# A change to a kernel

A Trainium2 kernel in raw Bass. Each change is traced through the code before it is run; then its result is given, and at the end why.

## The inputs

From the reference program:

~~~python
kernel_name = 'mk_decoder_preln_d1_seqx_r4_f050b2'
~~~

The reference program's inputs, by name, type and shape:

~~~text
x: float32 [2, 512, 1024]
ctx_4096: float32 [2, 1024, 1024]
L0_attn_w_in: float32 [2568, 1024]
L0_attn_conv_w: float32 [1536, 4]
L0_attn_conv_b: float32 [1536]
L0_attn_A_log: float32 [8]
L0_attn_D: float32 [8]
L0_attn_dt_bias: float32 [8]
L0_attn_w_out: float32 [1024, 1024]
L0_attn_ln1_w: float32 [1024]
L0_attn_ln2_w: float32 [1024]
L0_attn_gate_w: float32 [3584, 1024]
L0_attn_up_w: float32 [3584, 1024]
L0_attn_down_w: float32 [1024, 3584]
L0_xattn_x1_scale: float32 [1]
L0_xattn_x1_zp: float32 [1]
L0_xattn_x2_scale: float32 [1]
L0_xattn_x2_zp: float32 [1]
L0_ffn_w1: float32 [3584, 1024]
L0_ffn_mean_w1: float32 [3584, 1024]
L0_ffn_w2: float32 [1024, 3584]
L0_ffn_mean_w2: float32 [1024, 3584]
L0_ffn_w3: float32 [3584, 1024]
L0_ffn_mean_w3: float32 [3584, 1024]
~~~

## The kernel

This version passes the check below. Parts that the changes do not touch are left out, as marked.

~~~python
import numpy as np
import concourse.bass as bass
from concourse import mybir
F32 = mybir.dt.float32
F32R = mybir.dt.float32r
BF16 = mybir.dt.bfloat16
ALU = mybir.AluOpType
ACT = mybir.ActivationFunctionType
P = 128
BATCH, SEQ, DM = 2, 512, 1024
TOK = BATCH * SEQ
KT = DM // P
HEADS, GROUPS = 8, 2
# ... lines 14 to 17 left out
CONV_TILES = (2 * 256 + DM) // P
INTER = 3584
ITILES = INTER // P
EPS = 1e-5
MAGIC = 1.5 * 2 ** 23
# ... lines 23 to 25 left out
CTX_TILES = BATCH * KT
PAIRS = ITILES // 2
KH = KT // 2
H = 512
SC_PAIRS = PAIRS // 2
RING = 7
NG, ND = PAIRS * 14, 2 * 7 * SC_PAIRS
BASE_G = (0, NG + ND)
BASE_D = (NG, 2 * NG + ND)
W_END = (NG + ND, 2 * (NG + ND))
SUMMED = (1, 2, 4, 5)
# ... lines 37 to 40 left out
def step_of(w):
    m = 0 if w < W_END[0] else 1
    if w < BASE_D[m]:
        p, i = divmod(w - BASE_G[m], 14)
        return m, "g", p, i // 2, i % 2
    d, k = divmod(w - BASE_D[m], SC_PAIRS)
    return m, "d", d // 7, d % 7, k
WSUM = {}
for _w in range(W_END[1]):
    if step_of(_w)[3] in SUMMED:
# ... lines 51 to 63 left out
FORM_AT = {}
# ... lines 65 to 86 left out
FORM_WHAT = {n: what for what, n in FORM_NO.items()}
# ... lines 88 to 90 left out
        self.eng, self.sem, self.base, self.n = eng, sem, 0, 0
    def then(self, ins):
        ins.then_inc(self.sem, 1)
        self.n += 1
        self.eng.wait_ge(self.sem, self.base + self.n)
# ... lines 96 to 101 left out
def build(nc, x_t, ctx, w_mamba, w_dt, w_gu, w_dn, f_gu, f_dn, b_gu, b_dn, params, shapes_only,
          out_t, hs_spill, x_sum, x2_spill, q2_spill, u_spill, wd_spill):
    KB = 1024
    base = -(-nc.sbuf_base // 64) * 64
    def at(name, offset, shape, dt):
        return nc.alloc_sbuf_tensor_at(name, shape, dt, offset=base + offset)
# ... lines 108 to 123 left out
    xbc = at("conv_out", R0 + 32 * KB, [P, CONV_TILES, TOK], F32)
    W0 = 176 * KB
# ... lines 126 to 140 stand in the diff
    URA = at("inner_ring_a", 128 * KB, [P, 5, 2, H], F32R)
    URAf = at("inner_ring_a_f32", 128 * KB, [P, 5, 2, H], F32)
# ... lines 143 to 148 left out
    ctx_in = at("ctx_in", 192 * KB, [P, DM], F32)
    q2_out = at("q2_out", 196 * KB, [P, DM], BF16)
    rawF = (at("raw_even", 128 * KB, [P, 2, 4, H], F32), at("raw_odd", 96 * KB, [P, 2, 4, H], F32))
# ... lines 152 to 154 left out
    TX = (at("first_copy_a", 88 * KB, [P, 2, H], F32), at("first_copy_b", 120 * KB, [P, 2, H], F32))
    TU = (at("second_copy_a", 92 * KB, [P, 2, H], F32), at("second_copy_b", 124 * KB, [P, 2, H], F32))
# ... lines 157 to 163 stand in the diff
    def scr_u(j):
        return scr_r[:, j, :]
# ... lines 166 to 182 stand in the diff
        return 14 * group + 2 * k + member
    def d_tile(m, kind, k):
# ... lines 185 to 203 left out
    ones = small("ones", [P, P])
    ones_bf = small("ones_bf", [P, P], BF16)
# ... lines 206 to 216 left out
    coef3 = small("coeff_parts", [P, 4])
    coef = small("coeff", [P, 4])
    qc = small("quant_columns", [P, 8])
    colterm = small("column_terms", [P, CTX_TILES])
# ... lines 221 to 224 left out
    PA, PDT, PQ = PD + HEADS, PD + 2 * HEADS, PD + 3 * HEADS
    X1S, X1Z, X2S, X2Z = (par[:, PQ + i:PQ + i + 1] for i in range(4))
    RS1, RS2, S12, D1, D2, KDD, ZC1 = (qc[:, i:i + 1] for i in range(7))
    ps = [nc.alloc_psum_tensor(f"pair{i}", [P, TOK], F32) for i in range(4)]
    def bank(n):
        return ps[n // 2][:, (n % 2) * H:(n % 2 + 1) * H]
    BANK_A, BANK_C, BANK_B = (0, 2), (1, 3), (4, 5)
# ... lines 232 to 250 stand in the diff
    s_conv, s_silu = sem("conv_summed"), sem("conv_silu")
    s_dtm, s_dte, s_dts, s_csm, s_csx, s_exps = (sem(n) for n in ("dt_summed", "dt_exp_in", "dt_act", "cs_summed", "cs_exp_in", "cs_exp"))
# ... lines 253 to 259 left out
    s_zs = sem("z_silu")
# ... lines 261 to 267 stand in the diff
    s_pd, s_wsum, s_whi, s_wlo = sem("product_done"), sem("weight_sum"), sem("weight_hi"), sem("weight_lo")
# ... lines 269 to 276 stand in the diff
    s_dif, s_sign, s_form = sem("second_diff"), sem("second_sign"), sem("second_formed")
    s_sd, s_do_st = sem("down_raw_in"), sem("down_formed_stored")
    s_x1, s_u2, s_c5 = sem("first_copied"), sem("second_copied"), sem("fifth_copied")
# ... lines 280 to 282 left out
    s_ld = [[sem(f"down_in{g}_{k}") for k in range(SC_PAIRS)] for g in range(2)]
    s_xq = [sem(f"x_quarter_in{i}") for i in range(4)]
    s_do, s_x2, s_out = sem("down_taken"), sem("x2_stored"), sem("out_stored")
# ... lines 286 to 299 left out
    def _(sp):
# ... lines 301 to 341 left out
        def load_quarter(m, sc, kind, k):
            group = GROUP[kind][0]
            if kind < 4:
                j = 2 * (SC_PAIRS * sc + k) + kind % 2
                col = slice(H * (kind // 2), H * (kind // 2 + 1))
# ... lines 347 to 349 left out
            else:
                pair = SC_PAIRS * sc + k
                sp.wait_ge(s_uo[kind - 4], 16 * (m * PAIRS + pair + 1))
                src = u_spill[m * PAIRS + pair, kind - 4]
            sp.dma_start(d_tile(m, kind, k), src).then_inc(s_ld[group // 2][k], 16)
# ... lines 355 to 362 stand in the diff
                t = turn // 2
                sp.wait_ge(s_pd, gw(m, last, t, 1) + 1)
# ... lines 365 to 368 left out
        def down_loads(m):
            if m == 0:
# ... lines 371 to 377 stand in the diff
                sp.wait_ge(s_uo[i], 16 * PAIRS * (m + 1))
            sp.wait_ge(s_pr[2], PAIRS * (m + 1))
# ... lines 380 to 428 left out
        sp.wait_ge(s_wlo, W_END[0])
        sp.wait_ge(s_ulo, ND)
        for i in range(CTX_TILES):
            sp.wait_ge(s_q2o, 16 * (i + 1))
            sp.dma_start(q2[:, i, :], q2_spill[i]).then_inc(s_q2, 16)
        def load_second(p, x):
            if p >= 2:
                sp.wait_ge(s_wlo, gw(1, p - 2, 6, x) + 1)
            elif p == 1:
# ... lines 438 to 444 stand in the diff
            what = FORM_WHAT[f]
            if what[0] == "d":
# ... lines 447 to 480 left out
        for sc, t, quad in ((1, 1, 0), (1, 4, 3), (1, 5, 1), (1, 6, 2)):
# ... lines 482 to 486 left out
    def _(pool):
# ... lines 488 to 517 left out
        for m in range(2):
            for p in range(PAIRS):
                for turn in range(15):
# ... lines 521 to 531 left out
                        store_inner(m, p, 1)
# ... lines 533 to 541 stand in the diff
            for n, (w, a) in enumerate(((WH, a_hi), (WH, a_lo), (WL, a_hi))):
                for half in range(2):
# ... lines 544 to 562 left out
        def ones_mm(out, src, first, last):
            for half in range(2):
# ... lines 565 to 574 stand in the diff
        def head_mean(b):
            for j in range(KT // 2):
                pe.wait_ge(s_hpair, b * (KT // 2) + j + 1)
                ins = half_ones(ps[2], xbc[:, j, :], b, j == 0, j == KT // 2 - 1)
            ins.then_inc(s_hm, 1)
# ... lines 580 to 588 stand in the diff
                for n, (w, a) in enumerate(((WH, AH), (WH, AL), (WL, AH))):
                    ins = pe.matmul(ps[s][:, HALF[b]], w[:, s, k * P:(k + 1) * P], a[:, k, HALF[b]],
# ... lines 591 to 682 left out
        def product(w, m, p, t, x):
# ... lines 684 to 711 left out
            slot = w % RING
            for kk in range(KH):
# ... lines 714 to 720 stand in the diff
            ins.then_inc(s_pd, 1)
        def down_step(w, m, sc, t, k):
            pe.wait_ge(s_wlo, w + 1)
            u = w - BASE_D[m]
            pe.wait_ge(s_ulo, m * ND + u + 1)
            d = sc * 7 + t
            if k == 0:
                if d >= 2:
                    pe.wait_ge(s_do, 4 * (m * 14 + d - 1))
                elif d == 0:
                    pe.wait_ge(s_c12, 2 * PAIRS * (m + 1))
                else:
                    pe.wait_ge(s_gs, 4 * PAIRS * (m + 1))
                    pe.wait_ge(s_pr[2], PAIRS * (m + 1))
# ... lines 735 to 737 left out
            for q in range(KH):
                out = bank(4 * (d % 2) + q)
                col = slice(q * P, (q + 1) * P)
                for n, (wt, a) in enumerate(((WRH, ur_hi(us)), (WRH, ur_lo(us)), (WRL, ur_hi(us)))):
# ... lines 742 to 793 stand in the diff
        def weights_hi(n, slot):
# ... lines 795 to 797 left out
            act.activation(WH[:, slot, :], raw[:, slot, :], ACT.Copy).then_inc(s_hi, 1)
        def weights_hi_at(turn, per_turn, n0, slot):
# ... lines 800 to 811 stand in the diff
            own.then(act.activation(scr(4), scr(3), ACT.Ln))
            act.activation(scr(5), scr(4), ACT.Exp, scale=-0.5).then_inc(s_root, 1)
        def raw_in(m, p, x, j):
# ... lines 815 to 818 left out
            else:
                act.wait_ge(s_rc[p % 2][x], 16 * (p // 2 + 1))
        def weight_hi(w):
            m, stage, i, j, l = step_of(w)
# ... lines 823 to 867 left out
        def inner_hi(w):
# ... lines 869 to 892 left out
            else:
                act.wait_ge(s_wlo, BASE_D[m])
                if m == 0 and slot >= 5:
                    act.wait_ge(s_q2o, 16 * CTX_TILES)
# ... lines 897 to 900 left out
            act.activation(ur_hi(slot), src, ACT.Copy, scale=-1.0 if t == 2 else 1.0).then_inc(s_uhi, 1)
        def comb_hi(m, t):
# ... lines 903 to 912 stand in the diff
                act.wait_ge(s_c11, 2 * pp + 1)
                act.activation(G[m][:, 0, :], G[m][:, 0, :], ACT.Silu).then_inc(s_gs, 1)
            elif i == 9:
                act.wait_ge(s_c22, 2 * pp + 1)
                act.activation(G[m][:, 3, :], G[m][:, 3, :], ACT.Silu, scale=-1.0).then_inc(s_gs, 1)
# ... lines 918 to 924 left out
        def psum_copy(w):
            m, _, p, t, x = step_of(w)
# ... lines 927 to 956 left out
        def form_tile(f):
            what = FORM_WHAT[f]
            if what[0] == "d":
                return stage_d[:, :]
            return rawF[what[1] % 2][:, what[2], 2 * what[3]:2 * what[3] + 2, :].rearrange("p a h -> p (a h)")
        def form_sign(f):
# ... lines 963 to 969 stand in the diff
                if i < NG and i in (2, 4, 6, 8):
                    comb_hi(m, i // 2 + 2)
                if i + 5 > 6 and w + 5 < W_END[m]:
                    weight_hi(w + 5)
                    if i + 5 >= NG:
                        inner_hi(w + 5)
                if m == 0 and i - 1 in CF_AT:
                    coeff_abs(CF_AT[i - 1])
                if m == 1 and i - 1 in FORM_AT:
                    form_sign(FORM_AT[i - 1])
                if 1 <= i <= NG:
                    psum_copy(w - 1)
                if i < NG:
                    gate_out(m, i % 14, i // 14)
        act.sem_inc(s_z, 1)
        def head_squares(b, ks):
# ... lines 986 to 1029 left out
        with act.Fori(0, BATCH) as b:
            act.wait_ge(s_seq, b + 1)
            for c in range(CHUNKS):
# ... lines 1033 to 1036 left out
                for h in range(HEADS):
                    ins = act.activation(att[:, h, :], ps[1][:, h * P:(h + 1) * P], ACT.Exp,
                                         bias=cur[:, 1, c * HEADS + h:c * HEADS + h + 1])
# ... lines 1040 to 1050 left out
        act.activation(AH[:, KT - 1, :], xbc[:, 4 + KT - 1, :], ACT.Copy).then_inc(s_ah, 1)
        for o in range(KT):
# ... lines 1053 to 1058 left out
            if o >= 3:
                act.wait_ge(s_sqd, o - 2)
# ... lines 1061 to 1079 stand in the diff
        own = Steps(dve, s_dve)
        TT, TS, STT = dve.tensor_tensor, dve.tensor_scalar, dve.scalar_tensor_tensor
        def weights_lo(hi_count, slot, rslot):
            dve.wait_ge(s_hi, hi_count)
            TT(WL[:, slot, :], raw[:, rslot, :], WH[:, slot, :].bitcast(F32), ALU.subtract).then_inc(s_ready, 1)
        dve.memset(ones[:, :], 1.0).then_inc(s_const, 1)
        dve.memset(ones_bf[:, :], 1.0).then_inc(s_const, 1)
# ... lines 1087 to 1091 left out
        own.then(dve.tensor_copy(wdt_hl[:, :, 0, :], wdt[:, :, :]))
        own.then(TT(wdt_hl[:, :, 1, :], wdt[:, :, :], wdt_hl[:, :, 0, :].bitcast(F32), ALU.subtract))
# ... lines 1094 to 1109 stand in the diff
            own.then(STT(scr(4), scr(5), -0.5, scr(5), ALU.mult, ALU.mult))
            own.then(TT(scr(4), scr(4), scr(3), ALU.mult))
            own.then(STT(scr(5), scr(4), 1.5, scr(5), ALU.add, ALU.mult))
# ... lines 1113 to 1121 left out
        def var_done(e):
            dve.wait_ge(s_sqd, e * KT)
# ... lines 1124 to 1168 left out
        def inner_sum(w):
# ... lines 1170 to 1172 left out
            b11, b12, b21, b22 = (d_tile(m, n, k) for n in range(4, 8))
# ... lines 1174 to 1184 left out
        def inner_lo(w):
            m, _, sc, t, k = step_of(w)
            u = w - BASE_D[m]
            slot = u % RING
            dve.wait_ge(s_uhi, m * ND + u + 1)
            hi = ur_hi(slot).bitcast(F32)
            if t == 2:
                STT(ur_lo(slot), d_tile(m, 4, k), -1.0, hi, ALU.mult, ALU.subtract).then_inc(s_ulo, 1)
            else:
# ... lines 1194 to 1213 stand in the diff
                if kk < KH:
                    if t < 2:
                        make(m, ("b11", "b21")[t], kk)
                    elif t == 2:
# ... lines 1218 to 1232 stand in the diff
            m, _, p, t, x = step_of(w)
            pp = m * PAIRS + p
            g, tx, tu = G[m], TX[m][:, x, :], TU[m][:, x, :]
            if t == 1:
# ... lines 1237 to 1240 left out
                TT(g[:, 0, :] if x == 0 else tx, tx, bank(BANK_A[x]), ALU.add).then_inc(s_c11, 1)
# ... lines 1242 to 1269 left out
        def down_out(w):
            m, _, sc, t, k = step_of(w)
            if k < SC_PAIRS - 1:
                return
            d = m * 14 + sc * 7 + t
            for quad, op in {0: ((0, ALU.add),), 1: ((0, ALU.add),), 2: ((1, ALU.add),), 3: ((3, ALU.subtract),),
                             4: ((3, ALU.subtract),), 5: ((1, ALU.add),), 6: ((2, ALU.subtract),)}[t]:
                dve.wait_ge(s_xq[quad], 16 * (m + 1))
                if d % 14:
# ... lines 1279 to 1285 stand in the diff
            if c >= 1:
                dve.wait_ge(s_ab, c)
            TT(dif_ps[:, :], dif[:, c % 2, 0, :], dif[:, c % 2, 1, :], ALU.subtract).then_inc(s_cd, 1)
        def quantize(i):
            dve.wait_ge(s_ci, 16 * (i + 1))
            own.then(TS(ctx_in[:, :], ctx_in[:, :], RS2, X2Z, ALU.mult, ALU.add))
            own.then(TS(ctx_in[:, :], ctx_in[:, :], 0.0, 255.0, ALU.max, ALU.min))
            if i >= 1:
                dve.wait_ge(s_q2o, 16 * i)
            TS(q2_out[:, :], ctx_in[:, :], MAGIC, -(MAGIC + QMID), ALU.add, ALU.add).then_inc(s_qr, 1)
        def form_tile(f):
            what = FORM_WHAT[f]
# ... lines 1298 to 1300 left out
        def form_diff(f):
            what = FORM_WHAT[f]
# ... lines 1303 to 1309 stand in the diff
            what = FORM_WHAT[f]
# ... lines 1311 to 1322 stand in the diff
                if i < NG and i in (2, 4, 6, 8):
                    comb(m, i // 2 + 2)
                if 1 <= i <= NG:
                    gate_up_out(w - 1)
                elif i > NG:
                    down_out(w - 1)
                if i + 6 > 6 and w + 6 < W_END[m]:
                    if step_of(w + 6)[3] in SUMMED:
                        weight_sum(w + 6)
                    if w + 6 in USUM:
                        inner_sum(w + 6)
                if i + 5 > 6 and w + 5 < W_END[m]:
                    weight_lo(w + 5)
                    if i + 5 >= NG:
                        inner_lo(w + 5)
                if m == 0 and i in CF_AT:
                    coeff_diff(CF_AT[i])
                if m == 0 and i in CTX_AT:
                    quantize(CTX_AT[i])
                if m == 1 and i in FORM_AT:
                    form_diff(FORM_AT[i])
                if m == 1 and i - 1 in FORM_AT:
                    form_weight(FORM_AT[i - 1])
# ... lines 1346 to 1355 stand in the diff
                w = BASE_G[m] + n
# ... lines 1357 to 1360 left out
        def head_mean(b):
            dve.wait_ge(s_hm, b + 1)
            own.then(TS(scr_u(0)[:, HALF[b]], ps[2][:, HALF[b]], 1.0 / DM, None, ALU.mult))
        def head_centre(b, ks):
# ... lines 1365 to 1371 stand in the diff
                dve.wait_ge(s_x[b][j], 32)
                TT(xbc[:, j, HALF[b]], hs[:, 2 * j, HALF[b]], hs[:, 2 * j + 1, HALF[b]], ALU.add).then_inc(s_hpair, 1)
        def head_rsqrt(b):
            v, y, t = (scr_u(j)[:, HALF[b]] for j in (3, 5, 4))
            dve.wait_ge(s_hroot, b + 1)
# ... lines 1377 to 1527 left out
        add_square(KT - 1)
# ... lines 1529 to 1585 stand in the diff
    import concourse.bacc as _bacc
    from concourse.bass_utils import run_bass_kernel_spmd as _run
    f = {k: np.asarray(v) for k, v in inputs.items()}
    def rows(w):
        return w.reshape(-1, P, KT, P).transpose(0, 3, 2, 1).reshape(-1, P, BLK)
    def pairs(gate, up):
        tiles = np.stack([rows(gate), rows(up)], axis=1)
# ... lines 1593 to 1630 left out
    spills = {n: nc.dram_tensor(n, s, BF16 if n == "q2_spill" else F32, kind="Internal").ap() for n, s in shapes.items()}
# ... lines 1632 to 1635 left out
~~~

## The check

Each version is built for the chip and then run in the instruction-level simulator with its race detector on. The run must end, and the outputs must be finite and agree with the reference within bounds. A version can fail by a data race, a semaphore race, a deadlock, NaN or inf, wrong values, a read of memory that it has not written, or a refusal by the build. The simulator fills memory that was never written with NaN and refuses most reads of bytes that still belong to an earlier tile.

## Change 1, to the kernel above

~~~diff
--- before.py
+++ after.py
@@ -126,15 +126,13 @@
     raw = at("weights_raw", W0, [P, 2, BLK], F32)
     WH = at("weights_hi", W0 + 8 * KB, [P, 2, BLK], F32R)
     WL = at("weights_lo", W0 + 16 * KB, [P, 2, BLK], F32R)
-    TL = at("comb_lo", 0, [P, 7, KH, H], F32R)
-    TLf = at("comb_lo_f32", 0, [P, 7, KH, H], F32)
-    TH0 = at("comb_hi0", 56 * KB, [P, KH, H], F32R)
-    TH0f = at("comb_hi0_f32", 56 * KB, [P, KH, H], F32)
-    TH14 = (at("comb_hi14_a", 96 * KB, [P, 4, KH, H], F32R), at("comb_hi14_b", 64 * KB, [P, 4, KH, H], F32R))
-    TH14f = (at("comb_hi14_a_f32", 96 * KB, [P, 4, KH, H], F32), at("comb_hi14_b_f32", 64 * KB, [P, 4, KH, H], F32))
-    TH56 = at("comb_hi56", 176 * KB, [P, 2, KH, H], F32R)
-    TH56f = at("comb_hi56_f32", 176 * KB, [P, 2, KH, H], F32)
-    VA = at("comb_t2", 184 * KB, [P, KH, H], F32)
+    T_HI = ((56, 96, 104, 112, 120, 176, 184), (0, 16, 80, 48, 176, 184, 32))
+    T_LO = ((0, 8, 16, 24, 32, 40, 48), (8, 24, 88, 56, 72, 64, 40))
+    def combs(name, offsets, dt):
+        return [[at(f"{name}{m}{t}", o * KB, [P, KH, H], dt) for t, o in enumerate(row)] for m, row in enumerate(offsets)]
+    THr, THf = combs("comb_hi", T_HI, F32R), combs("comb_hi_f32_", T_HI, F32)
+    TLr, TLf = combs("comb_lo", T_LO, F32R), combs("comb_lo_f32_", T_LO, F32)
+    VA = (THf[0][6], THf[1][6])
     WRH = at("ring_hi", 148 * KB, [P, RING, H], F32R)
     WRL = at("ring_lo", 162 * KB, [P, RING, H], F32R)
     WRS = at("ring_sum", 162 * KB, [P, RING, H], F32)
@@ -157,7 +155,7 @@
     X = (at("x_mid", 64 * KB, [P, KT, TOK], F32), at("x_last", 96 * KB, [P, KT, TOK], F32))
     xm = X[0]
     xc = at("centred", 96 * KB, [P, KT, TOK], F32)
-    q1 = at("q1", 0, [P, KT, TOK], BF16)
+    q1 = [at(f"q1_{b}", 8 * b * KB, [P, KT, SEQ], BF16) for b in range(BATCH)]
     q2 = at("q2", 16 * KB, [P, CTX_TILES, DM], BF16)
     scr_c0 = at("scratch_c0", 48 * KB, [P, 4, TOK], F32)
     scr_c1 = at("scratch_c1", 176 * KB, [P, 4, TOK], F32)
@@ -166,17 +164,16 @@
     dt_rows = scr_r[0:2 * HEADS, 0, :]
     def scr_c(j):
         return scr_c0[:, j, :] if j < 4 else scr_c1[:, j - 4, :]
-    def TH(m, t):
-        return TH0[:, :, :] if t == 0 else TH14[m][:, t - 1, :, :] if t < 5 else TH56[:, t - 5, :, :]
+    def six(k):
+        k = k % 6
+        return scr_c((1, 2, 6)[k // 2])[:, HALF[k % 2]]
     def raw_tile(m, p, x, j):
         if m == 1:
             return rawF[p % 2][:, x, j, :]
         return rawA[:, x, j, :] if j < 2 else rawB[:, x, :] if j == 2 else rawC[:, p % 2, x, :]
     def spot(m, n):
         t, r = divmod(n, 8)
-        if r >= 4:
-            return TLf[:, t, r - 4, :]
-        return TH0f[:, r, :] if t == 0 else TH14f[m][:, t - 1, r, :] if t < 5 else TH56f[:, t - 5, r, :]
+        return THf[m][t][:, r, :] if r < 4 else TLf[m][t][:, r - 4, :]
     GROUP = {0: (0, 0), 4: (0, 1), 1: (1, 0), 6: (1, 1), 2: (2, 0), 3: (2, 1), 5: (3, 0), 7: (3, 1)}
     def home(kind, k):
         group, member = GROUP[kind]
@@ -232,19 +229,20 @@
     dif_ps = ps[3]
     HALF = (slice(0, H), slice(H, TOK))
     QROW, QCOL = (0, 0, KH, KH), (0, 1, 0, 1)
+    COL = ((HALF[1], HALF[0]), (HALF[0], HALF[1]))
     def sem(name):
         return nc.alloc_semaphore(name)
     s_par = sem("params_in")
     s_x = [[sem(f"x_pair_in{b}{j}") for j in range(KT // 2)] for b in range(BATCH)]
-    s_hm, s_hxc, s_hsq, s_hvar = sem("head_mean_summed"), sem("head_centred"), sem("head_squares"), sem("head_var_summed")
-    s_ht, s_hroot = sem("head_var_ready"), sem("head_root_ready")
+    s_hm, s_hxc, s_hsq, s_hvar = sem("norm_mean_summed"), sem("norm_centred"), sem("norm_squares"), sem("norm_var_summed")
+    s_ht, s_hroot = sem("norm_var_ready"), sem("norm_root_ready")
     s_ha, s_hah, s_hact = sem("head_act_value"), sem("head_act_hi"), sem("head_act_ready")
     s_raw = [sem(f"raw_in{i}") for i in range(2)]
     s_spill, s_reload = sem("hs_spilled"), sem("hs_reloaded")
     s_xcopy, s_xsum = sem("x_copied"), sem("x_sum_stored")
     s_const = sem("constants_ready")
     s_hi, s_ready, s_used = sem("weights_hi_ready"), sem("raw_consumed"), sem("block_used")
-    s_mean, s_xc, s_sq, s_sqd = sem("mean_summed"), sem("centred_ready"), sem("square_ready"), sem("square_used")
+    s_sq, s_sqd = sem("square_ready"), sem("square_used")
     s_t, s_root = sem("var_ready"), sem("root_ready")
     s_a, s_ah, s_act = sem("act_value"), sem("act_hi_ready"), sem("act_ready")
     s_hs, s_hfree = sem("hs_ready"), sem("h_region_free")
@@ -261,7 +259,8 @@
     s_h, s_xs = sem("h_tile_ready"), sem("x_tiles_summed")
     s_cd, s_ab = sem("coeff_diff"), sem("coeff_abs")
     s_cp, s_csumd = sem("coeff_parts_ready"), sem("coeff_summed")
-    s_q1, s_qa = sem("q1_ready"), sem("rounded")
+    s_v, s_relu, s_q1, s_qa = sem("scaled"), sem("clipped_below"), sem("q1_ready"), sem("rounded")
+    s_colt, s_rowt, s_x1c, s_x1r, s_psum = (sem(n) for n in ("column_terms", "row_terms", "x_with_column", "x_with_row", "pool_sum"))
     s_col, s_row, s_xo, s_xt = sem("column_sums"), sem("row_sums"), sem("ctx_product"), sem("ctx_taken")
     s_dve, s_act_own = sem("dve_steps"), sem("act_steps")
     s_tv, s_thi, s_tlo = sem("comb_value"), sem("comb_hi"), sem("comb_lo")
@@ -269,8 +268,7 @@
     s_usum, s_uhi, s_ulo = sem("inner_sum"), sem("inner_hi"), sem("inner_lo")
     s_ra = [sem(f"raw_a1_in{x}") for x in range(2)]
     s_rb = [sem(f"raw_a21_in{x}") for x in range(2)]
-    s_rc = [[sem(f"raw_a22_in{i}{x}") for x in range(2)] for i in range(2)]
-    s_rf = [[sem(f"raw_second_in{i}{x}") for x in range(2)] for i in range(2)]
+    s_rc = [[sem(f"raw_parity_in{i}{x}") for x in range(2)] for i in range(2)]
     s_cf = [sem(f"coeff_in{i}") for i in range(2)]
     s_ci, s_qr, s_q2o, s_q2 = sem("ctx_in"), sem("q2_rounded"), sem("q2_stored"), sem("q2_in")
     s_base = [sem(f"base_in{i}") for i in range(2)]
@@ -355,8 +353,8 @@
         def load_x_quarter(m, quad):
             src = (x_sum, x2_spill)[m]
             rows = slice(QROW[quad], QROW[quad] + KH)
-            sp.dma_start(X[m][:, rows, HALF[QCOL[quad]]],
-                         src[rows, :, HALF[QCOL[quad]]].rearrange("k p t -> p k t")).then_inc(s_xq[quad], 16)
+            sp.dma_start(X[m][:, rows, COL[m][QCOL[quad]]],
+                         src[rows, :, COL[m][QCOL[quad]]].rearrange("k p t -> p k t")).then_inc(s_xq[quad], 16)
         def first_down_loads(m, turn):
             last = PAIRS - 1
             if turn % 2 == 1:
@@ -371,7 +369,7 @@
                 sp.wait_ge(s_cd, CF_BLOCKS)
             else:
                 sp.wait_ge(s_wlo, gw(1, PAIRS - 1, 6, 1) + 1)
-                sp.wait_ge(s_x2, 16 * KT)
+                sp.wait_ge(s_x2, 32 * KT)
             load_x_quarter(m, 0)
             load_x_quarter(m, 1)
             for i in range(4):
@@ -438,7 +436,7 @@
                 sp.wait_ge(s_tv, ALL_MADE[1])
             else:
                 sp.wait_ge(s_pd, W_END[0])
-            sp.dma_start(rawF[p % 2][:, x, :, :], f_gu[p, x].rearrange("p (j h) -> p j h", j=4)).then_inc(s_rf[p % 2][x], 16)
+            sp.dma_start(rawF[p % 2][:, x, :, :], f_gu[p, x].rearrange("p (j h) -> p j h", j=4)).then_inc(s_rc[p % 2][x], 16)
         def load_base(f):
             if f >= 2:
                 sp.wait_ge(s_form, f - 1)
@@ -533,9 +531,21 @@
                     if turn == 14:
                         store_inner(m, p, 2)
             if m == 0:
-                for o in range(KT):
-                    pool.wait_ge(s_xt, o + 1)
-                    pool.dma_start(x2_spill[o], xm[:, o, :]).then_inc(s_x2, 16)
+                for b in range(BATCH):
+                    pool.wait_ge(s_rowt, b + 1)
+                    for o in range(KT):
+                        pool.wait_ge(s_x1c, b * KT + o + 1)
+                        tile = xm[:, o, HALF[b]]
+                        pool.tensor_tensor(tile, tile, scr_c(0)[:, HALF[b]], ALU.add).then_inc(s_x1r, 1)
+                    total = scr_c(7)[:, HALF[b]]
+                    for o in range(1, KT):
+                        pool.wait_ge(s_xt, b * KT + o + 1)
+                        if o >= 2:
+                            pool.wait_ge(s_psum, b * (KT - 1) + o - 1)
+                        ins = pool.tensor_tensor(total, xm[:, 0, HALF[b]] if o == 1 else total, xm[:, o, HALF[b]], ALU.add)
+                        ins.then_inc(s_psum, 1)
+                    for o in range(KT):
+                        pool.dma_start(x2_spill[o][:, HALF[b]], xm[:, o, HALF[b]]).then_inc(s_x2, 16)
     @blk.tensor
     def _(pe):
         def three(out, wi, wcol, a_hi, a_lo, first, last):
@@ -565,10 +575,6 @@
                 ins = pe.matmul(out[:, half * 512:(half + 1) * 512], ones[:, :],
                                 src[:, half * 512:(half + 1) * 512], start=first, stop=last)
             return ins
-        def var_sums(e, scr):
-            for k in range(KT):
-                pe.wait_ge(s_sq, (e - 1) * KT + k + 1)
-                ones_mm(ps[3], scr(1 + k % 2), k == 0, k == KT - 1).then_inc(s_sqd, 1)
         pe.sem_inc(s_stage, 1)
         def half_ones(out, src, b, first, last):
             return pe.matmul(out[:, HALF[b]], ones[:, :], src[:, HALF[b]], start=first, stop=last)
@@ -580,9 +586,7 @@
         def head_var(b, ks):
             for k in ks:
                 pe.wait_ge(s_hsq, b * KT + k + 1)
-                ins = half_ones(ps[3], xbc[:, 4 + k, :], b, k == 0, k == KT - 1)
-                if k == KT - 1:
-                    ins.then_inc(s_hvar, 1)
+                half_ones(ps[3], xbc[:, 4 + k, :], b, k == 0, k == KT - 1).then_inc(s_hvar, 1)
         def first_half(k, b):
             pe.wait_ge(s_hact, b * KT + k + 1)
             for s in range(2):
@@ -714,7 +718,7 @@
                 if p == 0 and x == 0:
                     pe.wait_ge(s_tlo, (m * 7 + t) * KH + kk + 1)
                 col = slice(kk * P, (kk + 1) * P)
-                hi, lo = TH(m, t)[:, kk, :], TL[:, t, kk, :]
+                hi, lo = THr[m][t][:, kk, :], TLr[m][t][:, kk, :]
                 for n, (wt, a) in enumerate(((WRH, hi), (WRH, lo), (WRL, hi))):
                     ins = pe.matmul(out, wt[:, slot, col], a, start=t in (0, 1, 3) and kk == 0 and n == 0,
                                     stop=kk == KH - 1 and n == 2, skip_group_check=True)
@@ -742,52 +746,74 @@
                     ins = pe.matmul(out, wt[:, slot, col], a, start=t in (0, 1, 3) and k == 0 and n == 0,
                                     stop=k == SC_PAIRS - 1 and n == 2, skip_group_check=True)
             ins.then_inc(s_pd, 1)
-        def feed_forward(m):
-            for w in range(BASE_G[m], W_END[m]):
-                _, stage, i, j, l = step_of(w)
+        def feed_forward(first, last):
+            for w in range(first, last):
+                m, stage, i, j, l = step_of(w)
                 if stage == "g":
                     product(w, m, i, j, l)
                 else:
                     down_step(w, m, i, j, l)
-        feed_forward(0)
-        pe.wait_ge(s_xs, 1)
-        ones_mm(ps[0], scr_c(7), True, True).then_inc(s_mean, 1)
-        pe.wait_ge(s_cp, 1)
-        pe.matmul(ps[2][:, 0:4], ones[:, :], coef3[:, :], start=True, stop=True).then_inc(s_csumd, 1)
-        var_sums(2, scr_c)
-        pe.wait_ge(s_q2, 16 * CTX_TILES)
-        for b in range(BATCH):
+        def ctx_mean(e, out, done):
+            b = e % 2
+            pe.wait_ge(*done)
+            pe.matmul(out, ones[:, :], scr_c(7)[:, HALF[b]], start=True, stop=True).then_inc(s_hm, 1)
+        def ctx_var(e, out):
+            for k in range(KT):
+                pe.wait_ge(s_hsq, KT * e + k + 1)
+                pe.matmul(out, ones[:, :], six(k), start=k == 0, stop=k == KT - 1).then_inc(s_hvar, 1)
+        def column_sums(b, out):
+            pe.wait_ge(s_q2, 16 * KT * (b + 1))
             for o in range(KT):
                 for k in range(KT):
-                    ins = pe.matmul(ps[2][:, 512 + b * KT + o:513 + b * KT + o], q2[:, b * KT + k, o * P:(o + 1) * P],
-                                    ones_bf[:, 0:1], start=k == 0, stop=k == KT - 1)
-        ins.then_inc(s_col, 1)
-        def ctx_mm(o, k):
-            for b in range(BATCH):
-                ins = pe.matmul(ps[o % 2][:, b * SEQ:(b + 1) * SEQ], q2[:, b * KT + k, o * P:(o + 1) * P],
-                                q1[:, k, b * SEQ:(b + 1) * SEQ], start=k == 0, stop=k == KT - 1)
-            return ins
-        pe.wait_ge(s_root, 3)
-        for k in range(KT):
-            pe.wait_ge(s_q1, k + 1)
-            for half in range(2):
-                ins = pe.matmul(ps[3][:, half * 512:(half + 1) * 512], ones_bf[:, :], q1[:, k, half * 512:(half + 1) * 512],
-                                start=k == 0, stop=k == KT - 1)
-            if k == KT - 1:
-                ins.then_inc(s_row, 1)
-            for o in range(2):
-                ins = ctx_mm(o, k)
-                if k == KT - 1:
-                    ins.then_inc(s_xo, 1)
-        for o in range(2, KT):
-            pe.wait_ge(s_xt, o - 1)
+                    ins = pe.matmul(out[:, o:o + 1], q2[:, b * KT + k, o * P:(o + 1) * P], ones_bf[:, 0:1],
+                                    start=k == 0, stop=k == KT - 1)
+            ins.then_inc(s_col, 1)
+        def row_sums(b, out):
             for k in range(KT):
-                ins = ctx_mm(o, k)
-            ins.then_inc(s_xo, 1)
-        pe.wait_ge(s_xs, 2)
-        ones_mm(ps[2], scr_c(7), True, True).then_inc(s_mean, 1)
-        var_sums(3, scr_c)
-        feed_forward(1)
+                ins = pe.matmul(out, ones_bf[:, :], q1[b][:, k, :], start=k == 0, stop=k == KT - 1)
+            ins.then_inc(s_row, 1)
+        def ctx_mm(b, o, k):
+            return pe.matmul(bank(o % KH), q2[:, b * KT + k, o * P:(o + 1) * P], q1[b][:, k, :], start=k == 0, stop=k == KT - 1)
+        def ctx_first(b):
+            for k in range(KT):
+                pe.wait_ge(s_q1, b * KT + k + 1)
+                for o in range(KH):
+                    ins = ctx_mm(b, o, k)
+                    if k == KT - 1:
+                        ins.then_inc(s_xo, 1)
+        def ctx_second(b):
+            for o in range(KH, KT):
+                pe.wait_ge(s_xt, b * KT + o - KH + 1)
+                for k in range(KT):
+                    ins = ctx_mm(b, o, k)
+                ins.then_inc(s_xo, 1)
+        feed_forward(BASE_G[0], W_END[0] - 4)
+        ctx_mean(2, bank(0), (s_xs, 1))
+        pe.wait_ge(s_cp, 1)
+        pe.matmul(bank(2)[:, 0:4], ones[:, :], coef3[:, :], start=True, stop=True).then_inc(s_csumd, 1)
+        feed_forward(W_END[0] - 4, W_END[0] - 3)
+        ctx_var(2, bank(1))
+        column_sums(0, bank(3))
+        feed_forward(W_END[0] - 3, W_END[0])
+        pe.wait_ge(s_ht, 3)
+        pe.wait_ge(s_colt, 1)
+        ctx_first(0)
+        pe.wait_ge(s_do, 4 * 14)
+        row_sums(0, bank(4))
+        ctx_mean(3, bank(7), (s_xs, 2))
+        ctx_var(3, bank(6))
+        ctx_second(0)
+        column_sums(1, bank(5))
+        pe.wait_ge(s_xt, KT)
+        ctx_first(1)
+        ctx_mean(4, bank(7), (s_psum, KT - 1))
+        row_sums(1, bank(4))
+        ctx_var(4, bank(6))
+        ctx_second(1)
+        ctx_mean(5, bank(7), (s_psum, 2 * (KT - 1)))
+        feed_forward(BASE_G[1], BASE_G[1] + 2)
+        ctx_var(5, bank(6))
+        feed_forward(BASE_G[1] + 2, W_END[1])
     @blk.scalar
     def _(act):
         own = Steps(act, s_act_own)
@@ -800,12 +826,6 @@
             act.wait_ge(s_raw[slot], turn * (8 * per_turn) + 16 * (n0 // 2 + 1))
             act.wait_ge(s_used, turn * per_turn + (n0 - 1))
             act.activation(WH[:, slot, :], raw[:, slot, :], ACT.Copy).then_inc(s_hi, 1)
-        def squares(e, src, scr, ready, count):
-            for k in range(KT):
-                act.wait_ge(ready, count + k + 1)
-                if (e - 1) * KT + k >= 2:
-                    act.wait_ge(s_sqd, (e - 1) * KT + k - 1)
-                act.activation(scr(1 + k % 2), src[:, k, :], ACT.Square).then_inc(s_sq, 1)
         def root(n, scr):
             act.preload_act_table_set("natural_log_exp_and_others")
             act.wait_ge(s_t, n)
@@ -903,10 +923,8 @@
             name = ("b11", "b21", "t2", "t1", "t3", "b22", "t4")[t]
             for kk in range(KH):
                 act.wait_ge(s_tv, N_MAKE[m, name, kk])
-                if m == 1 and t == 1 and kk == 0:
-                    act.wait_ge(s_x2, 16 * KT)
-                src = VA[:, kk, :] if t in (0, 2) else TLf[:, (0, 6, 0, 3, 4, 5, 6)[t], kk, :]
-                act.activation(TH(m, t)[:, kk, :], src, ACT.Copy, scale=-1.0 if t == 2 else 1.0).then_inc(s_thi, 1)
+                src = (VA[m] if t in (0, 2) else TLf[m][(0, 6, 0, 3, 4, 5, 6)[t]])[:, kk, :]
+                act.activation(THr[m][t][:, kk, :], src, ACT.Copy, scale=-1.0 if t == 2 else 1.0).then_inc(s_thi, 1)
         def gate_out(m, i, p):
             pp = m * PAIRS + p
             if i == 3:
@@ -963,7 +981,7 @@
             act.wait_ge(s_dif, f + 1)
             act.activation(form_tile(f), form_tile(f), ACT.Sign).then_inc(s_sign, 1)
         def feed_forward(m):
-            for t in range(3):
+            for t in range(0 if m == 0 else 2, 3):
                 comb_hi(m, t)
             for w in range(BASE_G[m], W_END[m]):
                 i = w - BASE_G[m]
@@ -1061,19 +1079,53 @@
             act.activation(scr_u(1 + o % 2 if o else 7), hres[:, o, :], ACT.Square).then_inc(s_sq, 1)
         root(2, scr_u)
         feed_forward(0)
-        squares(2, xc, scr_c, s_xc, 0)
+        def ctx_squares(e):
+            for k in range(KT):
+                act.wait_ge(s_hxc, KT * e + k + 1)
+                if k >= 6:
+                    act.wait_ge(s_hvar, KT * e + k - 5)
+                act.activation(six(k), xc[:, k, HALF[e % 2]], ACT.Square).then_inc(s_hsq, 1)
+        def ctx_root(e):
+            col = HALF[e % 2]
+            act.preload_act_table_set("natural_log_exp_and_others")
+            act.wait_ge(s_ht, e + 1)
+            own.then(act.activation(scr_c(4)[:, col], scr_c(3)[:, col], ACT.Ln))
+            act.activation(scr_c(5)[:, col], scr_c(4)[:, col], ACT.Exp, scale=-0.5).then_inc(s_hroot, 1)
+        def ctx_round(b):
+            for k in range(KT + 2):
+                if k < KT:
+                    act.wait_ge(s_v, b * KT + k + 1)
+                    act.activation(six(k), six(k), ACT.Relu, bias=X1Z).then_inc(s_relu, 1)
+                if k >= 2:
+                    act.wait_ge(s_qa, b * KT + k - 1)
+                    act.activation(q1[b][:, k - 2, :], six(k - 2), ACT.Identity, bias=ZC1).then_inc(s_q1, 1)
+        def ctx_columns(b):
+            act.wait_ge(s_colt, b + 1)
+            for o in range(KT):
+                tile = xm[:, o, HALF[b]]
+                act.activation(tile, tile, ACT.Identity, bias=colterm[:, b * KT + o:b * KT + o + 1]).then_inc(s_x1c, 1)
+        ctx_squares(2)
+        ctx_root(2)
+        ctx_round(0)
+        ctx_columns(0)
+        ctx_squares(3)
         form_sign(0)
         form_sign(1)
-        root(3, scr_c)
-        for k in range(KT):
-            act.wait_ge(s_qa, k + 1)
-            act.activation(q1[:, k, :], scr_c(6 + k % 2), ACT.Identity, bias=ZC1).then_inc(s_q1, 1)
+        ctx_root(3)
+        ctx_round(1)
+        ctx_squares(4)
+        ctx_columns(1)
+        for w in range(4):
+            weight_hi(BASE_G[1] + w)
+        ctx_root(4)
         form_sign(2)
         form_sign(3)
-        squares(3, xc, scr_c, s_xc, KT)
-        for w in range(7):
+        comb_hi(1, 0)
+        comb_hi(1, 1)
+        ctx_squares(5)
+        for w in range(4, RING):
             weight_hi(BASE_G[1] + w)
-        root(4, scr_c)
+        ctx_root(5)
         feed_forward(1)
     @blk.vector
     def _(dve):
@@ -1094,16 +1146,14 @@
         dve.memset(coef3[:, :], 0.0)
         dve.reciprocal(RS1, X1S)
         dve.reciprocal(RS2, X2S)
-        TT(S12, X1S, X2S, ALU.mult)
+        own.then(TT(S12, X1S, X2S, ALU.mult))
         TS(D1, X1Z, -1.0, QMID, ALU.mult, ALU.add)
         own.then(TS(D2, X2Z, -1.0, QMID, ALU.mult, ALU.add))
         dve.memset(ZC1, -(MAGIC + QMID))
         own.then(TS(KDD, D1, D2, float(DM), ALU.mult, ALU.mult))
-        def centre(e, psum, src, dst, scr):
-            dve.wait_ge(s_mean, e)
-            own.then(TS(scr(0), psum[:, :], 1.0 / DM, None, ALU.mult))
-            for k in range(KT):
-                TT(dst[:, k, :], src[:, k, :], scr(0), ALU.subtract).then_inc(s_xc, 1)
+        own.then(TT(KDD, KDD, S12, ALU.mult))
+        own.then(TT(D1, D1, S12, ALU.mult))
+        own.then(TT(D2, D2, S12, ALU.mult))
         def rsqrt(n, scr, scale, bias):
             TS(scr(3), ps[3][:, :], scale, bias, ALU.mult, ALU.add).then_inc(s_t, 1)
             dve.wait_ge(s_root, n)
@@ -1194,20 +1244,20 @@
                 src = ur_sum(slot) if t in (3, 6) else d_tile(m, {0: 4, 1: 6, 4: 5, 5: 7}[t], k)
                 TT(ur_lo(slot), src, hi, ALU.subtract).then_inc(s_ulo, 1)
         def make(m, name, kk):
-            dst = {"b11": VA[:, kk, :], "b21": TLf[:, 6, kk, :], "b22": TLf[:, 5, kk, :], "b12": TLf[:, 4, kk, :]}[name]
+            dst = {"b11": VA[m], "b21": TLf[m][6], "b22": TLf[m][5], "b12": TLf[m][4]}[name][:, kk, :]
             k = kk if name in ("b11", "b12") else KH + kk
-            half = HALF[0] if name in ("b11", "b21") else HALF[1]
+            half = COL[m][0 if name in ("b11", "b21") else 1]
             if m == 0:
                 STT(dst, hres[:, k, half], par[:, PL2 + k:PL2 + k + 1], scr_u(5)[:, half], ALU.mult, ALU.mult).then_inc(s_tv, 1)
             else:
                 TT(dst, xc[:, k, half], scr_c(5)[:, half], ALU.mult).then_inc(s_tv, 1)
         def comb_lo(m, t, kk):
             dve.wait_ge(s_thi, (m * 7 + t) * KH + kk + 1)
-            dst, hi = TL[:, t, kk, :], TH(m, t)[:, kk, :].bitcast(F32)
+            dst, hi = TLr[m][t][:, kk, :], THr[m][t][:, kk, :].bitcast(F32)
             if t == 2:
-                STT(dst, VA[:, kk, :], -1.0, hi, ALU.mult, ALU.subtract).then_inc(s_tlo, 1)
-            else:
-                src = VA[:, kk, :] if t == 0 else TLf[:, 6 if t == 1 else t, kk, :]
+                STT(dst, VA[m][:, kk, :], -1.0, hi, ALU.mult, ALU.subtract).then_inc(s_tlo, 1)
+            else:
+                src = (VA[m] if t == 0 else TLf[m][6 if t == 1 else t])[:, kk, :]
                 TT(dst, src, hi, ALU.subtract).then_inc(s_tlo, 1)
         def comb(m, t):
             for kk in range(KH + 1):
@@ -1218,15 +1268,15 @@
                         make(m, "b22", kk)
                         make(m, "b12", kk)
                         dve.wait_ge(s_tv, N_MAKE[m, "b12", kk])
-                        TT(TLf[:, 4, kk, :], TLf[:, 5, kk, :], TLf[:, 4, kk, :], ALU.subtract).then_inc(s_tv, 1)
+                        TT(TLf[m][4][:, kk, :], TLf[m][5][:, kk, :], TLf[m][4][:, kk, :], ALU.subtract).then_inc(s_tv, 1)
                         dve.wait_ge(s_tv, N_MAKE[m, "t3", kk])
-                        TT(VA[:, kk, :], TLf[:, 4, kk, :], VA[:, kk, :], ALU.add).then_inc(s_tv, 1)
+                        TT(VA[m][:, kk, :], TLf[m][4][:, kk, :], VA[m][:, kk, :], ALU.add).then_inc(s_tv, 1)
                     elif t == 3:
                         dve.wait_ge(s_tv, N_MAKE[m, "t2", kk])
-                        TT(TLf[:, 3, kk, :], VA[:, kk, :], TLf[:, 5, kk, :], ALU.subtract).then_inc(s_tv, 1)
+                        TT(TLf[m][3][:, kk, :], VA[m][:, kk, :], TLf[m][5][:, kk, :], ALU.subtract).then_inc(s_tv, 1)
                     elif t == 6:
                         dve.wait_ge(s_tv, N_MAKE[m, "t2", kk])
-                        TT(TLf[:, 6, kk, :], VA[:, kk, :], TLf[:, 6, kk, :], ALU.subtract).then_inc(s_tv, 1)
+                        TT(TLf[m][6][:, kk, :], VA[m][:, kk, :], TLf[m][6][:, kk, :], ALU.subtract).then_inc(s_tv, 1)
                 if kk >= 1:
                     comb_lo(m, t, kk - 1)
         def gate_up_out(w):
@@ -1279,7 +1329,7 @@
                     dve.wait_ge(s_do, 4 * d)
                 dve.wait_ge(s_pd, w + 1)
                 for q in range(KH):
-                    tile = X[m][:, QROW[quad] + q, HALF[QCOL[quad]]]
+                    tile = X[m][:, QROW[quad] + q, COL[m][QCOL[quad]]]
                     TT(tile, tile, bank(4 * ((sc * 7 + t) % 2) + q), op).then_inc(s_do, 1)
         def coeff_diff(c):
             dve.wait_ge(s_cf[c % 2], 32 * (c // 2 + 1))
@@ -1303,7 +1353,7 @@
             if what[0] == "d":
                 dve.wait_ge(s_sd, 16 * (what[1] + 1))
             else:
-                dve.wait_ge(s_rf[what[1] % 2][what[2]], 16 * (what[1] // 2 + 1))
+                dve.wait_ge(s_rc[what[1] % 2][what[2]], 16 * (PAIRS // 2 + what[1] // 2 + 1))
             dve.wait_ge(s_base[f % 2], 16 * (f // 2 + 1))
             TT(form_tile(f), form_tile(f), base_in[:, f % 2, :], ALU.subtract).then_inc(s_dif, 1)
         def form_weight(f):
@@ -1311,12 +1361,8 @@
             kind = 2 if what[0] == "d" else what[2]
             dve.wait_ge(s_sign, f + 1)
             STT(form_tile(f), form_tile(f), coef[:, kind:kind + 1], base_in[:, f % 2, :], ALU.mult, ALU.add).then_inc(s_form, 1)
-        total = scr_c(7)
-        def sum_columns(done, col):
-            for n in done:
-                own.then(TT(total[:, col], xm[:, 0, col] if n == 1 else total[:, col], xm[:, n, col], ALU.add))
         def feed_forward(m):
-            for t in range(3):
+            for t in range(0 if m == 0 else 2, 3):
                 comb(m, t)
             for w in range(BASE_G[m], W_END[m]):
                 i = w - BASE_G[m]
@@ -1346,10 +1392,8 @@
                 if m == 0 and i == NG + 10:
                     dve.wait_ge(s_ab, CF_BLOCKS)
                     dve.tensor_reduce(coef3[:, 0:3], coef_all[:, :, :], mybir.AxisListType.X, ALU.add).then_inc(s_cp, 1)
-                if m == 0 and i == NG + ND - 4:
-                    dve.wait_ge(s_do, 4 * 13)
-                    sum_columns(range(1, KT), HALF[1])
-                    sum_columns(range(1, KH), HALF[0])
+                if m == 0 and i == NG + ND - 6:
+                    return
             down_out(W_END[m] - 1)
         def prefill(m, ws):
             for n in ws:
@@ -1365,7 +1409,7 @@
             for k in ks:
                 TT(hs[:, k, HALF[b]], hs[:, k, HALF[b]], scr_u(0)[:, HALF[b]], ALU.subtract).then_inc(s_hxc, 1)
         def head_var(b):
-            dve.wait_ge(s_hvar, b + 1)
+            dve.wait_ge(s_hvar, KT * (b + 1))
             TS(scr_u(3)[:, HALF[b]], ps[3][:, HALF[b]], (1.0 + EPS) / DM, EPS * EPS, ALU.mult, ALU.add).then_inc(s_ht, 1)
         def head_pairs(b):
             for j in range(KT // 2):
@@ -1529,57 +1573,88 @@
         var_done(1)
         rsqrt(2, scr_u, 1.0 / DM, EPS)
         feed_forward(0)
-        for n in range(KH, KT):
-            dve.wait_ge(s_do, 4 * 13 + n - KH + 1)
-            ins = TT(total[:, HALF[0]], total[:, HALF[0]], xm[:, n, HALF[0]], ALU.add)
-            if n < KT - 1:
-                own.then(ins)
-        ins.then_inc(s_xs, 1)
-        centre(1, ps[0], xm, xc, scr_c)
+        def x_sum_of(b, tiles, last):
+            total = scr_c(7)[:, HALF[b]]
+            for n in tiles:
+                ins = TT(total, xm[:, 0, HALF[b]] if n == 1 else total, xm[:, n, HALF[b]], ALU.add)
+                if n == last:
+                    ins.then_inc(s_xs, 1)
+                else:
+                    own.then(ins)
+        def ctx_centre(e, out):
+            col = HALF[e % 2]
+            dve.wait_ge(s_hm, e + 1)
+            own.then(TS(scr_c(0)[:, col], out, 1.0 / DM, None, ALU.mult))
+            for k in range(KT):
+                TT(xc[:, k, col], xm[:, k, col], scr_c(0)[:, col], ALU.subtract).then_inc(s_hxc, 1)
+        def ctx_rsqrt(e, out):
+            col = HALF[e % 2]
+            v, y, t = (scr_c(j)[:, col] for j in (3, 5, 4))
+            dve.wait_ge(s_hvar, KT * (e + 1))
+            TS(v, out, 1.0 / DM, EPS, ALU.mult, ALU.add).then_inc(s_ht, 1)
+            dve.wait_ge(s_hroot, e + 1)
+            own.then(STT(t, y, -0.5, y, ALU.mult, ALU.mult))
+            own.then(TT(t, t, v, ALU.mult))
+            own.then(STT(y, t, 1.5, y, ALU.add, ALU.mult))
+        def ctx_round(b):
+            for k in range(KT + 1):
+                if k < KT:
+                    if k >= 6:
+                        dve.wait_ge(s_q1, b * KT + k - 5)
+                    STT(six(k), xc[:, k, HALF[b]], RS1, scr_c(5)[:, HALF[b]], ALU.mult, ALU.mult).then_inc(s_v, 1)
+                if k >= 1:
+                    dve.wait_ge(s_relu, b * KT + k)
+                    TS(six(k - 1), six(k - 1), 255.0, MAGIC, ALU.min, ALU.add).then_inc(s_qa, 1)
+        def ctx_columns(b, out):
+            dve.wait_ge(s_col, b + 1)
+            TS(colterm[:, b * KT:(b + 1) * KT], out[:, 0:KT], D1, KDD, ALU.mult, ALU.add).then_inc(s_colt, 1)
+        def ctx_rows(b, out):
+            dve.wait_ge(s_row, b + 1)
+            TS(scr_c(0)[:, HALF[b]], out, D2, None, ALU.mult).then_inc(s_rowt, 1)
+        def ctx_take(b, tiles):
+            for o in tiles:
+                dve.wait_ge(s_x1r, b * KT + o + 1)
+                dve.wait_ge(s_xo, b * KT + o + 1)
+                tile = xm[:, o, HALF[b]]
+                STT(tile, bank(o % KH), S12, tile, ALU.mult, ALU.add).then_inc(s_xt, 1)
+        x_sum_of(0, range(1, KT), KT - 1)
+        ctx_centre(2, bank(0))
+        x_sum_of(1, range(1, KH), None)
         dve.wait_ge(s_csumd, 1)
-        own.then(TS(coef[:, :], ps[2][:, 0:4], 1.0 / (INTER * DM), None, ALU.mult))
+        own.then(TS(coef[:, :], bank(2)[:, 0:4], 1.0 / (INTER * DM), None, ALU.mult))
+        ctx_rsqrt(2, bank(1))
+        ctx_columns(0, bank(3))
+        ctx_round(0)
+        down_out(W_END[0] - 1)
+        dve.wait_ge(s_do, 4 * 14)
+        x_sum_of(1, range(KH, KT), KT - 1)
+        ctx_rows(0, bank(4))
+        ctx_centre(3, bank(7))
+        ctx_take(0, range(KH))
         form_diff(0)
         form_diff(1)
         form_weight(0)
         form_weight(1)
-        var_done(2)
-        rsqrt(3, scr_c, 1.0 / DM, EPS)
-        for k in range(KT):
-            if k >= 2:
-                dve.wait_ge(s_q1, k - 1)
-            v = scr_c(6 + k % 2)
-            own.then(STT(v, xc[:, k, :], RS1, scr_c(5), ALU.mult, ALU.mult))
-            own.then(TS(v, v, X1Z, 0.0, ALU.add, ALU.max))
-            TS(v, v, 255.0, MAGIC, ALU.min, ALU.add).then_inc(s_qa, 1)
-        dve.wait_ge(s_col, 1)
-        own.then(TS(colterm[:, :], ps[2][:, 512:512 + CTX_TILES], D1, KDD, ALU.mult, ALU.add))
-        rowt = scr_c(0)
-        dve.wait_ge(s_q1, KT)
-        dve.wait_ge(s_row, 1)
-        own.then(TS(rowt, ps[3][:, :], D2, None, ALU.mult))
-        for o in range(KT):
-            dve.wait_ge(s_xo, o + 1)
-            tmp = scr_c(1 + o % 2)
-            for b in range(BATCH):
-                half = slice(b * SEQ, (b + 1) * SEQ)
-                ins = STT(tmp[:, half], ps[o % 2][:, half], colterm[:, b * KT + o:b * KT + o + 1], rowt[:, half], ALU.add, ALU.add)
-            own.then(ins)
-            STT(xm[:, o, :], tmp, S12, xm[:, o, :], ALU.mult, ALU.add).then_inc(s_xt, 1)
-            if o >= 1:
-                dve.wait_ge(s_xt, o + 1)
-                ins = TT(total, xm[:, 0, :] if o == 1 else total, xm[:, o, :], ALU.add)
-                if o == KT - 1:
-                    ins.then_inc(s_xs, 1)
-                else:
-                    own.then(ins)
-            if o in (2, 4):
-                form_diff(o // 2 + 1)
-                form_weight(o // 2 + 1)
-        centre(2, ps[2], xm, xc, scr_c)
+        ctx_rsqrt(3, bank(6))
+        ctx_round(1)
+        ctx_take(0, range(KH, KT))
+        ctx_columns(1, bank(5))
+        ctx_centre(4, bank(7))
+        ctx_rows(1, bank(4))
         prefill(1, range(4))
+        ctx_take(1, range(KH))
+        ctx_rsqrt(4, bank(6))
+        ctx_take(1, range(KH, KT))
+        comb(1, 0)
+        form_diff(2)
+        form_diff(3)
+        comb(1, 1)
+        form_weight(2)
+        form_weight(3)
+        ctx_centre(5, bank(7))
         prefill(1, range(4, RING))
-        var_done(3)
-        rsqrt(4, scr_c, 1.0 / DM, EPS)
+        ctx_rsqrt(5, bank(6))
+        dve.wait_ge(s_x2, 32 * KT)
         feed_forward(1)
     block.__exit__(None, None, None)
 def kernel(**inputs):
~~~

### Trace

1. The hunks in order.
 - Comb tiles become `THr/TLr` at explicit KB offsets per m, and `VA` becomes a pair.
 - `q1` splits per batch.
 - `six(k)` gives half-tile scratch in scr_c(1), (2) and (6).
 - `spot` is rebuilt on the new tiles, and `COL` swaps column halves for m=0.
 - Semaphores: `s_hm/s_hxc/s_hsq/s_hvar/s_ht/s_hroot` now serve e=2..5 too. New are `s_v, s_relu, s_colt, s_rowt, s_x1c, s_x1r, s_psum`. `s_rf` folds into `s_rc`.
 - SP: `s_x2` target is 32*KT.
 - Pool adds the row term, sums tiles and stores halves.
 - PE: the context block is split by batch and threaded between down steps, including `pe.wait_ge(s_q2, 16 * KT * (b + 1))`.
 - ACT and DVE: per-batch centre, squares, root, round and take; feed_forward(0) on DVE returns at `i == NG + ND - 6`.

2. Do the m=1 offsets collide? Each tile is 4*512*4 B = 8 KiB. Hi sits at 0, 16, 80, 48, 176, 184, 32; lo at 8, 24, 88, 56, 72, 64, 40. These are 14 disjoint blocks covering 0-96 and 176-192. Under them lie q1 (0-16), q2 (16-48), scr_c0 (48-64), xm (64-96) and scr_c1 (176-192). `comb(1, 0)` and `comb(1, 1)` write 0-48 only. They come after `ctx_take(1, range(KH, KT))`, which waits `s_xo` 16, the last context matmul, and matmuls complete in order. Tiles over xm come in feed_forward(1), after `dve.wait_ge(s_x2, 32 * KT)`. That closes the removed ACT wait on `s_x2` as well, since ACT follows `s_tv`.

3. Does `COL` stay consistent? For m=0 both `make` and the down take use `COL[0]`, and so does `load_x_quarter`, so the gate/up columns are merely permuted. Quads 1 and 3 hold HALF[0], finished at d=12; quad 2 at d=13 is HALF[1]. Batch 0 is therefore ready one step early, as the new order needs.

4. The old `dve.wait_ge(s_do, 4 * 13)` before the sum is gone. Is `x_sum_of(0, ...)` ordered after the d=12 take? ND=98. The take of w=90 (t=5, k=6) happens at i=NG+91; the return is at i=NG+92, after weight_lo and inner_lo of step 97. In iteration 91, `inner_sum(w + 6)` for step 97 (t=6, source `ur_sum`) is issued after that take. ACT's inner_hi on that sum feeds `s_uhi`, which `inner_lo` of step 97 awaits. The DVE queue is strict FIFO, so that chain appears to cover the take; inner_hi's own wait is left out. No failure is established here.

5. Early return: are weights complete? At i=NG+92, w+5 is step 97, the last; w+6 is outside. PE can run to W_END, and `down_out(W_END[0] - 1)` comes later. PE's `ctx_mean(2)` waits `s_xs` 1, and DVE needs only steps up to 90 for that. No cycle.

6. PSUM: d=13 uses banks 4-7. The early context uses banks 0, 1, 2 and 3, freed by the d=12 take before `s_xs`. `ctx_first(0)` waits `s_ht` 3 and `s_colt` 1, so banks 0-3 have been read. Banks 4-7 are used after `s_do` 56. Bank reuse in `ctx_second` waits `s_xt`. For `feed_forward(BASE_G[1], BASE_G[1] + 2)`, `ctx_mean(5)` has waited `s_psum` 14, after `s_xt` 16.

7. Counts: heads leave `s_hxc`=16, `s_hsq`=16, `s_hvar`=16 (now one per k, with `head_var` waiting KT*(b+1)), `s_hm`=2 and `s_ht`=2. For e=2 the waits are 17 onward, `s_hvar` 24, `s_hm` 3, `s_hroot` 3. These agree.

8. `s_rc`: seven m=0 loads per parity give 112; the second phase waits 16*(7+p//2+1). Loads on one parity are serialized by raw buffer reuse and by the `s_pd`/`s_tv` gates. Counts agree.

9. `six` and Pool: `ctx_round` on DVE waits `s_q1` b*8+k-5 before reuse. `ctx_squares` waits `s_hvar` for k≥6. ACT's squares follow its own round reads. Pool waits `s_x1c`, `s_rowt` and `s_xt`, and its running total waits `s_psum`. The operands are SBUF, legal for Pool.

10. The `s_q2` wait. SP, unchanged: `sp.wait_ge(s_wlo, W_END[0])`, `sp.wait_ge(s_ulo, ND)`, then for i in 0..15 `sp.wait_ge(s_q2o, 16 * (i + 1))` and `sp.dma_start(q2[:, i, :], q2_spill[i]).then_inc(s_q2, 16)`. Does `s_q2o` serialize the loads? No: it counts the stores of the quantized tiles, and nothing makes load i+1 wait for load i. With the stores done, up to 16 loads are in flight on one semaphore.

11. The removed PE line waited `16 * CTX_TILES` = 256, the full sum, which only all loads together can meet. The new `column_sums(0, ...)` waits 16*8*1 = 128 and then reads `q2[:, 0..7, :]`. Is 128 met only by loads 0..7? The Trainium skill's DMA page says completion is not FIFO per issuing engine, and that increments are posted by up to 16 engines independently. It warns that two DMAs in flight on one semaphore let a wait pass before the earlier one has landed. Engine A may have posted its share for tiles 0..8 while engine B still owes tile 7: 9 increments from one, 7 from another, and the total is still 128. So increments of loads 8..15 can satisfy the wait.

12. Could another wait before `column_sums(0)` cover the loads? PE's preceding waits are on `s_hsq`, `s_cp`, `s_xs` and the down-step semaphores; none come from q2 loads. `ctx_first(0)` reads the same tiles with no further `s_q2` wait; its `s_colt` wait depends on column_sums(0) itself. The b=1 wait of 256 is the full total and sound. Elsewhere, as on `s_x[b][j]` and `s_ld[g][k]`, concurrent loads share a semaphore within a group, and the wait takes the group's full total.

13. Weighing: layout, counts, banks and cycles trace clean on the printed lines. What remains is the partial count 128 on a semaphore shared by 16 unordered loads. It is ambiguous on every schedule as a matter of which increments meet the wait, and the stale read of q2 behind it is only its possible consequence. The forecast is a semaphore race at PE's `s_q2` wait in `column_sums(0)`.

Verdict before the run: it fails with a semaphore race (chance of passing: 22 in 100).

### Result

The version failed with a semaphore race.

~~~text
SemaphoreRace: PE (I-7538) waits for semaphore $208 q2_in >= 128, which can be met by SP (I-906) (incremented it to 16), SP (I-908) (incremented it to 32), SP (I-910) (incremented it to 48), SP (I-912) (incremented it to 64), SP (I-914) (incremented it to 80), SP (I-916) (incremented it to 96), SP (I-918) (incremented it to 112), SP (I-920) (incremented it to 128) and also by SP (I-922) (incremented it to 144), SP (I-924) (incremented it to 160), SP (I-926) (incremented it to 176), SP (I-928) (incremented it to 192), SP (I-930) (incremented it to 208), SP (I-932) (incremented it to 224), SP (I-934) (incremented it to 240), SP (I-936) (incremented it to 256): on hardware the wait may pass after either.
~~~

## Trying a fix

Steps 10 to 13 found it: PE's `s_q2` wait for 128 in `column_sums(0)` counts loads 0 to 7, but SP's loads 8 to 15 can also meet it. SP must hold load 8 until 128 is reached; this also covers `ctx_first(0)` and needs no new semaphore.

~~~diff
--- before.py
+++ after.py
@@ -429,4 +429,6 @@
         for i in range(CTX_TILES):
             sp.wait_ge(s_q2o, 16 * (i + 1))
+            if i == KT:
+                sp.wait_ge(s_q2, 16 * KT)
             sp.dma_start(q2[:, i, :], q2_spill[i]).then_inc(s_q2, 16)
         def load_second(p, x):
~~~

Loads 8 to 15 are now issued only after all eight earlier loads have added their 128, so their increments follow those that PE's wait counts. PE's later wait for 256 is the full total. SP waits only on loads it has already issued, so no cycle arises, and no semaphore is added. The remaining risk is a second fault behind the first, in the reordered prefill and form steps, whose lines are partly left out. Chance of passing: 72 in 100.

The patched version deadlocked.

~~~text
DeadlockException: Deadlock detected!
simulate(): machine quiescent with 41 timeline(s) still parked — deadlock:
  core 0 I-14391: parked on SemWait { wait: SyncWait { sync_type: semaphore, id: 213, ant_name: Some("second_formed"), wait_mode: sem_ge_imm, wait_value: Some(3), wait_reg: None }, receive_overhead_ns: 4 }
  core 0 I-1844: parked on SemWait { wait: SyncWait { sync_type: semaphore, id: 182, ant_name: Some("ctx_taken"), wait_mode: sem_ge_imm, wait_value: Some(10), wait_reg: None }, receive_overhead_ns: 35 }
  core 0 I-1846: parked on DeviceAcquire { device: Engine { engine: Pool, component: WAIT_STAGE }, role: OTHER, parts: DeviceParts { mask: 65535, mode: 0 } }
  core 0 I-19706: parked on SemWait { wait: SyncWait { sync_type: semaphore, id: 213, ant_name: Some("second_formed"), wait_mode: sem_ge_imm, wait_value: Some(4), wait_reg: None }, receive_overhead_ns: 11 }
[cut]
~~~

### A second try, on top of the first

The first fault is gone; the run now reaches a deadlock it hid. Two timelines wait for `second_formed` at 3 and 4, likely ACT and DVE. By then only `form_weight(0)` and `form_weight(1)` have added to it. Change 1 put `prefill(1, range(4))` on DVE and the `weight_hi` loop over steps 0 to 3 on ACT ahead of forms 2 and 3, whose weights those steps likely read; the kernel before it formed them inside the take loop, before the prefill. DVE therefore never reaches `ctx_take(1, range(KH))`, so `ctx_taken` stays at 8 and the wait for 10, Pool's at `o == 1` of batch 1, is stuck. The message is cut after that. Both engines need forms 2 and 3 before those steps: moving one side alone would leave DVE and ACT waiting for each other.

~~~diff
--- before.py
+++ after.py
@@ -1118,9 +1118,9 @@
         ctx_squares(4)
         ctx_columns(1)
+        form_sign(2)
+        form_sign(3)
         for w in range(4):
             weight_hi(BASE_G[1] + w)
         ctx_root(4)
-        form_sign(2)
-        form_sign(3)
         comb_hi(1, 0)
         comb_hi(1, 1)
@@ -1644,4 +1644,8 @@
         ctx_centre(4, bank(7))
         ctx_rows(1, bank(4))
+        form_diff(2)
+        form_diff(3)
+        form_weight(2)
+        form_weight(3)
         prefill(1, range(4))
         ctx_take(1, range(KH))
@@ -1649,9 +1653,5 @@
         ctx_take(1, range(KH, KT))
         comb(1, 0)
-        form_diff(2)
-        form_diff(3)
         comb(1, 1)
-        form_weight(2)
-        form_weight(3)
         ctx_centre(5, bank(7))
         prefill(1, range(4, RING))
~~~

`s_form` reaches 4 before any prefill step, and ACT signs forms 2 and 3 once DVE has made their differences. `load_base(2)` and `load_base(3)` need only `s_form` 1 and 2, already met. Form order and counts stay as they were. PE's `ctx_var(4)` needs only ACT's squares, issued earlier. The remaining risk is left-out SP waits ahead of the base loads, or a later race that neither run reached. Chance of passing: 73 in 100.

The patched version passed the check.

The pass confirms the two moves together: the race and the deadlock are gone in the simulator, and the patched version was not run on a chip. It cures both faults but orders more than the race needs: SP holds loads 8 to 15 until loads 0 to 7 have landed, giving up their overlap, where one semaphore per batch would not. That steps 0 to 3 read forms 2 and 3, and that ACT and DVE were the waiting engines, was guessed at left-out lines.

## Why change 1 failed

The race is decided by a rule on the Trainium skill's DMA page: the engines of a DMA finish independently, and loads in flight on one semaphore can fill each other's count. For example, fourteen engines with 8 increments, one with 9 and one with 7 give 128 while tile 7 is incomplete. Before the change, `16 * CTX_TILES` protected the reads, a total that needs every load. A chip could be harmed too: the page reports stale reads from this pattern on trn2. This kernel was not run on one.

The rule of the second fault: an in-order engine must issue each producer ahead of any wait of its own that leads back to it, directly or through another engine. Only DVE's `form_weight` calls raise `second_formed`, so if the wait for 4 was DVE's, as the second try guessed, DVE waited for its own later `form_weight(3)`. Moving ACT's calls alone would then have left DVE waiting for itself, not the two engines for each other. The printed lines hold a further cycle, behind the one that stopped the run. `comb(1, 0)` waits for `s_thi` from `comb_hi(1, 0)`, which ACT reached only after `form_sign(2)`; that waits for `form_diff(2)`, which DVE issued after `comb(1, 0)`. Moving the forms ahead of the prefill removes this cycle as well.

The trace in hindsight. The forecast was right, and steps 10 to 12 decided it. Recounted: 8 loads × 16 = 128, 16 × 16 = 256, and 14 × 8 + 9 + 7 = 128.

Step 13 is false where it says that cycles trace clean. No step compared the order of the `form_*` calls with `prefill(1, range(4))` and the `weight_hi` loop, where the first try's run deadlocked, or with `comb(1, 0)` and `comb_hi(1, 0)`, a cycle on the printed lines that the run did not reach.

Step 4 rested on a left-out line, inner_hi's wait, and said so. Step 8's claim that loads of one parity are serialized also rests partly on left-out SP gates. The messages of the failing runs show none of those left-out lines. The patched version keeps both places and passes, which supports them in the simulator only.

To carry over. When a change lowers a wait on a semaphore shared by several unordered DMA loads from the full total to a partial count, check whether later loads can supply the increments; a group read early needs its own semaphore or an ordering of the loads. When it also reorders calls on two engines that feed each other, compare both orders call by call, because a race reported first can hide a deadlock.
